# A change to a kernel

A Trainium2 kernel in raw Bass. Each change is traced through the code before it is run; then its result is given, and at the end why.

## The inputs

From the reference program:

~~~python
kernel_name = 'mk_adaln_d1_jaxref_r4_04c994'
~~~

The reference program's inputs, by name, type and shape:

~~~text
L0_attn_hidden_states: float32 [4, 512, 512]
L0_attn_Wq: float32 [512, 384]
L0_attn_Wk: float32 [512, 384]
L0_attn_Wv: float32 [512, 768]
L0_attn_Wa: float32 [512, 6]
L0_attn_Wb: float32 [512, 6]
L0_attn_Wg: float32 [512, 768]
L0_attn_Wo: float32 [768, 512]
L0_attn_conv_wq: float32 [384, 4]
L0_attn_conv_wk: float32 [384, 4]
L0_attn_conv_wv: float32 [768, 4]
L0_attn_A_log: float32 [6]
L0_attn_dt_bias: float32 [6]
L0_attn_norm_weight: float32 [128]
L0_ffn_w_gate: float32 [2048, 512]
L0_ffn_w_up: float32 [2048, 512]
L0_ffn_w_down: float32 [512, 2048]
L0_c: float32 [4, 512]
L0_wmod: float32 [512, 3072]
~~~

## The kernel

This version passes the check below. Parts that the changes do not touch are left out, as marked.

~~~python
# ... lines 1 to 3 stand in the diff
NB, SEQ, D, H, DK, DV, FF = 4, 512, 512, 6, 64, 128, 2048
NS = SEQ // 128
HEADS = [0, 2, 4, 1, 3, 5]
EPS = 1e-5
NT1 = 19
CONSTS = ["ident", "SG", "LE", "CH0", "CH1"]
def constants():
    i = np.arange(128)
    r, c = i[:, None], i[None, :]
# ... lines 13 to 44 left out
def build(nc, x, W1, cw, dtb, alog, nw, Wo, cT, wmod, wg, cst, out):
# ... lines 46 to 48 left out
    def at(off, shape, dt=f32):
        names[0] += 1
        n = 4
        for s in shape[1:]:
            n *= s
        assert off % 32 == 0 and off + n <= 229216, (off, n)
        return nc.alloc_sbuf_tensor_at(f"t{names[0]}", shape, dt, offset=off)
# ... lines 56 to 58 left out
        def new(self, shape, dt=f32):
            n = 4
            for s in shape[1:]:
                n *= s
            t = at(self.p, shape, dt)
            self.p += (n + 31) // 32 * 32
            return t
# ... lines 66 to 69 left out
    scrN = nc.dram_tensor("scrN", (NB, SEQ, D), f32).ap()
    M = Map(16384)
# ... lines 72 to 74 left out
    C = {n: cs[:, i * 128:(i + 1) * 128] for i, n in enumerate(CONSTS)}
# ... lines 76 to 81 left out
    ident = C["ident"]
# ... lines 83 to 85 left out
    modT = M.new([128, 4, 4, NB])
# ... lines 87 to 96 left out
    top = M.p
    A_ = Map(top)
    Hhi, Hlo = A_.new([128, NB, 4, SEQ], f32r), A_.new([128, NB, 4, SEQ], f32r)
# ... lines 100 to 109 left out
    P_at = [top - (4 - i) * 12288 for i in range(4)]
# ... lines 111 to 116 left out
    p_off = top - NS * 24 * 128 * 4
# ... lines 118 to 153 left out
    XB = [B_.new([128, D]) for _ in range(2)]
    Woh = B_.new([128, H, D], f32r)
    wol_off = B_.p
    Wot = B_.new([128, H, D])
    Wol = at(wol_off, [128, H, D], f32r)
    gaB = B_.new([128, 2, D])
    XN1 = [B_.new([128, D]) for _ in range(2)]
    YB = [B_.new([128, D]) for _ in range(2)]
    assert B_.p <= 229216, B_.p
# ... lines 163 to 190 stand in the diff
    def pair(i):
        return PSt[:, 2 * i:2 * i + 2, 0:384].rearrange("p a (m t) -> p a m t", m=3)
    def run(i):
# ... lines 194 to 200 stand in the diff
            sems[name] = nc.alloc_semaphore(name)
        return sems[name]
    def at_least(tok):
        return sem(tok[0]), tok[1]
    plan, count = [], {}
    def step(kind, **f):
        f["kind"] = kind
        plan.append(f)
        return f
    def tick(name, by=1):
        count[name] = count.get(name, 0) + by
        return name, count[name]
    def bc(ap, axis, shape):
        return ap.unsqueeze(axis).broadcast_to(shape)
    order = [s * 4 + b for b in range(4) for s in range(4)]
# ... lines 216 to 236 left out
    def release(i, tok):
        bank_free[i] = tok
    wh = {"n": 0, "ring": 4, "free": {}}
    def split_w(j):
        h = wh["n"] % wh["ring"]
        wh["n"] += 1
        step("split_w", j=j, h=h, free=wh["free"].get(h))
        tick("a_whi")
        tick("v_wlo")
        if j + 2 < NT1:
# ... lines 247 to 254 stand in the diff
        pairs["free"][p] = tok
    def k2_sum(half):
        p, free = take()
        step("k2", half=half, bank=4 + 2 * p, free=free)
        pfree(p, ("a_k2c", half + 1))
# ... lines 260 to 332 left out
    wh.update(n=1, ring=2, free={0: last_k, 1: last_k})
# ... lines 334 to 341 left out
        p, free = take()
# ... lines 343 to 395 left out
        for _ in range(4):
# ... lines 397 to 409 left out
        for _ in range(3):
# ... lines 411 to 413 left out
        for _ in range(3):
# ... lines 415 to 536 left out
        p, free = take()
        step(kind, u=u, p=p, free=free)
# ... lines 539 to 544 left out
    def slot_of(u):
        has_rec, has_prep, has_post, has_tail = u < 16, u < 15, 1 <= u <= 16, 2 <= u <= 17
        if has_prep:
            step("pr_exb", u=u + 1)
        if has_post:
            step("po_sq", u=u - 1)
        if has_tail:
            step("po_yg", u=u - 2)
        if has_rec:
            step("rec_x", u=u)
        if u < 14:
            step("load_u", u=u + 2)
        yield
        if has_post:
            step("po_ln", u=u - 1)
            step("po_os", u=u - 1)
        if has_prep:
            prep_1(u + 1)
        if has_rec:
            step("rec_d", u=u)
        yield
        if has_post:
            ringed("po_tr", u - 1, ("v_oz", u))
        if has_prep:
            prep_2(u + 1)
        if has_tail:
            step("po_stat", u=u - 2)
        if has_rec:
            step("rec_q", u=u)
            ringed("rec_s", u, ("v_s", u + 1))
            step("rec_o", u=u)
        if has_prep:
            step("rec_v", u=u + 1)
        yield
        if has_tail:
            step("po_xn", u=u - 2)
            if u < 16:
                step("load_xb", u=u)
        if has_post:
            ringed("po_wo", u - 1, ("v_yg", u))
        if u < 14:
            step("pr_gm", u=u + 2)
        if 1 <= u < 15:
            step("load_g", u=u + 1)
        yield
    def weave(*gens):
        gens = [g_ for g_ in gens if g_ is not None]
        while gens:
# ... lines 593 to 608 stand in the diff
    step("pr_gm", u=0)
    step("pr_exb", u=0)
    prep_1(0)
# ... lines 612 to 650 stand in the diff
        fs = []
        for jj in range(2):
            j = 2 * q + jj
            i1, i2 = gub["n"] % 4, (gub["n"] + 1) % 4
            gub["n"] += 2
            k = fcount["n"] % 4
            n = fcount["n"]
            fcount["n"] += 1
            step("gu_gate", j=j, b=b, bank=i1, free=gub["free"][i1], n=n)
            gub["free"][i1] = tick("a_si")
            for _ in range(each):
                next(nrm, None)
            step("gu_up", j=j, b=b, bank=i2, free=gub["free"][i2], n=n, f=k, ffree=f_free.get(k))
            gub["free"][i2] = tick("v_gf")
            for _ in range(each):
                next(nrm, None)
            fs.append((k, j, n))
# ... lines 668 to 677 stand in the diff
        if b == 3:
            for k, j, n in fs:
                gw_free[j % 4] = done
    gw_free = {}
# ... lines 682 to 706 stand in the diff
        return u // 4, u % 4
    def place(u):
# ... lines 709 to 726 left out
    def ho(t):
        return t[:, :, :].rearrange("p (a m) t -> p a (m t)", a=2)
# ... lines 729 to 737 stand in the diff
            for n in range(lo, hi):
                for b in range(2):
# ... lines 740 to 744 left out
        return list(vals.items())
    def sync(e):
        def load_x(n):
# ... lines 748 to 750 left out
            e.dma_start(X[n % 5][:, :], x[u % 4, (u // 4) * 128:(u // 4) * 128 + 128, :]).then_inc(sem(f"d_x{n % 5}"), 16)
# ... lines 752 to 760 left out
        for st in plan:
# ... lines 762 to 803 left out
                e.wait_ge(sem("v_gn"), 10)
                e.wait_ge(sem("v_turn"), 4)
# ... lines 806 to 821 left out
            elif kind == "load_u":
# ... lines 823 to 826 left out
                elif u >= 2:
                    e.wait_ge(sem("rec_x"), u - 1)
                    e.wait_ge(sem("pr_kq"), u - 1)
                    e.wait_ge(sem("v_prep"), u - 1)
                for tok in tiles_stored(u, 0, 9):
                    e.wait_ge(*at_least(tok))
# ... lines 833 to 836 left out
            elif kind == "load_g":
                u = st["u"]
                p, c = place(u)
                if u >= 2:
                    e.wait_ge(sem("v_oz"), u - 1)
                for tok in tiles_stored(u, 9, 15):
                    e.wait_ge(*at_least(tok))
# ... lines 844 to 854 left out
            elif kind == "load_xb":
                u = st["u"]
                p, c = place(u)
                if u >= 2:
                    e.wait_ge(sem("p_x1"), u - 1)
# ... lines 860 to 862 left out
            elif kind == "po_xn":
                u = st["u"]
                p, c = place(u)
                e.wait_ge(sem("p_x1"), u + 1)
                e.wait_ge(sem("v_xn1"), u + 1)
                for half in range(2):
                    rows = slice(64 * half, 64 * half + 64)
                    e.dma_start(scrN[2 * p + half, c * 64:c * 64 + 64, :],
                                XN1[u % 2][rows, :]).then_inc(sem(f"d_x1{u % 2}"), 16)
                    e.dma_start(scrX[2 * p + half, c * 64:c * 64 + 64, :],
                                YB[u % 2][rows, :]).then_inc(sem(f"d_x1{u % 2}"), 16)
            elif kind == "load_ff":
                e.wait_ge(*at_least(st["wait"]))
# ... lines 876 to 913 stand in the diff
        def mm(o, l, r_, start, stop):
            return e.matmul(o, l, r_, start=start, stop=stop, skip_group_check=True)
        def mm3(o, lh, ll, rh, rl, first, stop):
            mm(o, lh, rh, first, False)
            mm(o, ll, rh, False, False)
            return mm(o, lh, rl, False, stop)
        def tr(o, i, idn):
            return e.transpose(o, i, idn)
        for st in plan:
# ... lines 923 to 946 left out
                mm(bank(st["bank"])[0:4, :], fold, modn[:, r % 2, :], True, True).then_inc(sem("mod_fold"), 1)
            elif kind == "turn_x":
# ... lines 949 to 956 left out
                t.then_inc(sem("tr"), 1)
# ... lines 958 to 990 left out
            elif kind == "sums":
                bk = bank(4 + 2 * st["p"])
# ... lines 993 to 1009 left out
            elif kind == "inv_kk":
# ... lines 1011 to 1013 left out
                for m in range(3):
                    for half in range(2):
                        for par in range(2):
                            r_ = slice(64 * par, 64 * par + 64)
                            kk_ = kcols(u)[r_, m, 64 * half:64 * half + 64]
# ... lines 1019 to 1042 left out
            elif kind == "gate_pair":
                b = st["b"]
                e.wait_ge(sem("v_gn"), 10)
                if st["free"]:
                    e.wait_ge(*at_least(st["free"]))
                mm(bank(st["bank"]), selp[:, b * 128:(b + 1) * 128], gnat[:, 0, :], True, True).then_inc(sem("grow"), 1)
            elif kind == "gate_row":
# ... lines 1050 to 1055 stand in the diff
                s, w = unit(u)
                e.wait_ge(*at_least(st["free"]))
                e.wait_ge(sem("a_exb"), 2 * u + 2)
                for m in range(3):
                    tr(bank(4 + 2 * p)[:, m * 128:m * 128 + 128], EXb[:, m, :, :].rearrange("p a t -> p (a t)"), ident)
                for m in range(3):
                    t = tr(bank(5 + 2 * p)[:, m * 128:m * 128 + 128], kcols(u)[:, m, :], ident)
# ... lines 1063 to 1074 left out
            elif kind == "pr_kq":
# ... lines 1076 to 1087 left out
                t.then_inc(sem("pr_kq"), 1)
            elif kind == "rec_v":
                u = st["u"]
                if u:
                    e.wait_ge(sem("a_dl"), u)
# ... lines 1093 to 1102 left out
                e.wait_ge(sem("v_prep"), u + 1)
                if before(u):
                    e.wait_ge(sem("v_s"), before(u))
# ... lines 1106 to 1114 left out
            elif kind == "rec_d":
# ... lines 1116 to 1122 left out
                t.then_inc(sem("rec_d"), 1)
            elif kind == "rec_q":
                u = st["u"]
                pp = place(u)[0]
                if u:
                    e.wait_ge(sem("v_os"), u)
# ... lines 1129 to 1135 left out
            elif kind == "rec_s":
                u, p = st["u"], st["p"]
                e.wait_ge(*at_least(st["free"]))
                e.wait_ge(sem("a_dl"), u + 1)
# ... lines 1140 to 1146 left out
            elif kind == "rec_o":
# ... lines 1148 to 1153 left out
                t.then_inc(sem("rec_o"), 1)
            elif kind == "po_tr":
                u, p = st["u"], st["p"]
                e.wait_ge(*at_least(st["free"]))
                e.wait_ge(sem("v_os"), u + 1)
# ... lines 1159 to 1161 left out
            elif kind == "po_wo":
# ... lines 1163 to 1166 left out
                    e.wait_ge(sem("p_wo"), 3)
                for h_ in range(6):
# ... lines 1169 to 1191 stand in the diff
                w_ = j % 4
                n = 0 if kind == "gu_gate" else 1
# ... lines 1194 to 1200 stand in the diff
                            k == 0, k == 3)
# ... lines 1202 to 1209 stand in the diff
                for n, (k, j, _) in enumerate(st["fs"]):
                    t = mm3(bank(st["bank"]), FH[k][:, tk], FL[k][:, tk], Ghi[j % 4][:, 2, :], Glo[j % 4][:, 2, :],
                            n == 0, n == 1)
                t.then_inc(sem("down"), 1)
    def scalar(e):
        def act(o, i, f, **kw):
            return e.activation(o, i, f, **kw)
# ... lines 1217 to 1220 left out
        def modulate(n, i_sh, i_sc, u, bk, dst, name):
            for k in range(4):
                t = act(dst[:, k, :], bank(bk)[:, k * 128:(k + 1) * 128], ACT.Identity,
                        scale=modT[:, i_sc, k, u % 4:u % 4 + 1], bias=modT[:, i_sh, k, u % 4:u % 4 + 1])
            t.then_inc(sem(name), 1)
        wait_s = {}
        e.preload_act_table_set("silu_and_others")
        for st in plan:
# ... lines 1229 to 1242 left out
            elif kind == "mod":
                b, k = st["b"], st["k"]
                i = 4 * b + k
                e.wait_ge(sem("tr"), 4 * b + 4)
                if i == 0:
                    e.wait_ge(sem("v_turn"), 2)
                if i >= 4:
                    e.wait_ge(sem("p_lo"), i - 3)
                act(HF[k][:, :], bank(4 + k), ACT.Identity, scale=modT[:, 1, k, b:b + 1],
                    bias=modT[:, 0, k, b:b + 1]).then_inc(sem("a_mod"), 1)
                e.wait_ge(sem("a_mod"), i + 1)
                act(Hhi[:, b, k, :], HF[k][:, :], ACT.Copy).then_inc(sem("a_hi"), 1)
# ... lines 1255 to 1301 left out
            elif kind == "k_silu":
                b = st["b"]
                kk_ = kbatch(b)
                e.wait_ge(sem("v_tap"), 9 * (b + 1))
                act(kk_, kk_, ACT.Silu).then_inc(sem("a_ksi"), 1)
            elif kind == "k2_square":
                g_ = st["g"]
# ... lines 1309 to 1316 left out
            elif kind == "k2":
# ... lines 1318 to 1320 left out
                act(kq[rows, :], bank(st["bank"])[rows, :], ACT.Copy).then_inc(sem("a_k2c"), 1)
# ... lines 1322 to 1339 left out
            elif kind == "inv_kk":
# ... lines 1341 to 1345 left out
                for c in range(2):
                    q = slice(64 * c + 32, 64 * c + 64)
                    act(Am[q, s, w * 6:w * 6 + 6, :], Ab[u % 2][q, :, 0:32], ACT.Copy).then_inc(sem("a_am"), 1)
            elif kind == "merge_a":
                u, p = st["u"], st["p"]
                e.wait_ge(sem("merge_a"), u + 1)
                for c in range(2):
                    q = slice(64 * c, 64 * c + 32)
                    act(evict(u)[q, :, :], PSt[q, 4 + 2 * p + c, 0:192].rearrange("p (h t) -> p h t", h=6),
                        ACT.Copy).then_inc(sem("a_mg"), 1)
# ... lines 1356 to 1361 left out
            elif kind == "gate_pair":
                b = st["b"]
                e.wait_ge(sem("grow"), b + 1)
                act(gaB[:, b, :], bank(st["bank"]), ACT.Copy).then_inc(sem("a_grow"), 1)
# ... lines 1366 to 1373 stand in the diff
                n = st["n"]
                w_, wh_ = Wot[:, 2 * n:2 * n + 2, :], Woh[:, 2 * n:2 * n + 2, :]
# ... lines 1376 to 1380 left out
                act(w_, w_, ACT.Copy, scale=nwt[:, 0:1]).then_inc(sem("a_wo"), 1)
                e.wait_ge(sem("a_wo"), 2 * n + 1)
                act(wh_, w_, ACT.Copy).then_inc(sem("a_wo"), 1)
            elif kind == "pr_exb":
# ... lines 1385 to 1390 left out
                for dst, src in ((EXb, EGR[:, u, :]), (EXq, EX[:, 0, u, :])):
                    act(dst[:, :, :, :], bc(src.rearrange("p (a m) -> p m a", a=2), 3, [128, 3, 2, 64]),
                        ACT.Copy).then_inc(sem("a_exb"), 1)
# ... lines 1394 to 1400 left out
            elif kind == "rec_d":
                u = st["u"]
                e.wait_ge(sem("rec_d"), u + 1)
                if u:
                    e.wait_ge(sem("rec_o"), u)
                act(heads(dl[:, :, :]), pair(0), ACT.Copy).then_inc(sem("a_dl"), 1)
            elif kind == "po_sq":
                u = st["u"]
                e.wait_ge(sem("rec_o"), u + 1)
# ... lines 1410 to 1412 left out
            elif kind == "po_ln":
                u = st["u"]
                e.wait_ge(sem("v_ms"), u + 1)
                if u:
                    e.wait_ge(sem("v_os"), u)
# ... lines 1418 to 1420 left out
            elif kind == "po_tr":
                u = st["u"]
                e.wait_ge(sem("v_oz"), u + 1)
                if u:
                    e.wait_ge(sem("po_wo"), u)
                act(OZh[:, :, :], OZ[:, :, :], ACT.Copy).then_inc(sem("a_ozh"), 1)
            elif kind == "po_stat":
                u = st["u"]
                e.wait_ge(sem("v_paggr"), u + 1)
                stat(u, u, "a_p")
            elif kind == "split_ff":
# ... lines 1432 to 1478 stand in the diff
        def tt(o, a, b, op):
            return e.tensor_tensor(o, a, b, op)
        def ts(o, a, s1, s2, o1, o2):
            if s2 is None:
                return e.tensor_scalar(o, a, s1, None, o1)
            return e.tensor_scalar(o, a, s1, s2, o1, o2)
# ... lines 1485 to 1491 left out
        for st in plan:
# ... lines 1493 to 1496 left out
            elif kind == "norm":
                n = st["n"]
                if 2 <= n:
# ... lines 1500 to 1502 left out
                    if i >= 4:
                        e.wait_ge(sem("tr"), i - 3)
                    ts(XN[i % 4][:, :], X[i % 5][:, :], mv[:, u, 0:1], rs[:, u:u + 1], ALU.subtract,
                       ALU.mult).then_inc(sem("v_xn"), 1)
                if n < 16:
                    e.wait_ge(sem(f"d_x{n % 5}"), 16 * (n // 5 + 1))
# ... lines 1509 to 1517 left out
                e.tensor_copy(modn[:, r % 2, :], bank(st["bank"])).then_inc(sem("v_mod"), 1)
            elif kind == "mod_turn":
                e.wait_ge(sem("turn"), st["n"] + 1)
                dst = modT[:, st["dst"], :, :].rearrange("p k b -> p (k b)")
                if st["dst"] % 2:
                    ts(dst, bank(st["bank"])[:, 0:16], 1.0, None, ALU.add, None).then_inc(sem("v_turn"), 1)
                else:
                    e.tensor_copy(dst, bank(st["bank"])[:, 0:16]).then_inc(sem("v_turn"), 1)
# ... lines 1526 to 1531 left out
                    e.wait_ge(sem("v_gn"), 5)
                ts(sgn[:, :], src, 0.0, 2.0, ALU.is_ge, ALU.mult).then_inc(sem("v_gn"), 1)
                e.wait_ge(sem("v_gn"), k + 1)
                ts(sgn[:, :], sgn[:, :], -1.0, None, ALU.add, None).then_inc(sem("v_gn"), 1)
                e.wait_ge(sem("v_gn"), k + 2)
                tt(gnat[:, n, :], src, sgn[:, :], ALU.mult).then_inc(sem("v_gn"), 1)
                e.wait_ge(sem("v_gn"), k + 3)
                ts(gnat[:, n, :], gnat[:, n, :], 0.25, None, ALU.max, None).then_inc(sem("v_gn"), 1)
                e.wait_ge(sem("v_gn"), k + 4)
                tt(gnat[:, n, :], gnat[:, n, :], sgn[:, :], ALU.mult).then_inc(sem("v_gn"), 1)
# ... lines 1542 to 1639 left out
                e.wait_ge(sem("v_gn"), 10)
                e.wait_ge(sem("v_turn"), 4)
# ... lines 1642 to 1699 left out
                tt(Kd[u % 2][:, :, :, :], bank(5 + 2 * p)[:, 0:384].rearrange("p (m a t) -> p m a t", m=3, a=2), decay, ALU.mult).then_inc(sem("v_kd"), 1)
# ... lines 1701 to 1705 left out
                   U[u % 2][:, 0:3, :].rearrange("p m t -> p (m t)"), ALU.mult).then_inc(sem("v_prep"), 1)
            elif kind == "pr_kq":
                u, p = st["u"], st["p"]
                e.wait_ge(sem("pr_kq"), u + 1)
                if u >= 2:
                    e.wait_ge(sem("v_ms"), u - 1)
# ... lines 1712 to 1716 left out
                    e.wait_ge(sem("rec_o"), u - 1)
# ... lines 1718 to 1729 left out
                    e.wait_ge(sem("rec_d"), u)
# ... lines 1731 to 1737 left out
                tt(heads(S[:, 6 * pp:6 * pp + 6, :]), heads(Sg[:, :, :]), pair(2 + p), ALU.add).then_inc(sem("v_s"), 1)
            elif kind == "po_sq":
# ... lines 1740 to 1743 left out
                e.tensor_reduce(ssq[:, u % 2, :], O2[:, :, :], mybir.AxisListType.X, ALU.add).then_inc(sem("v_red"), 1)
                e.wait_ge(sem("v_red"), u + 1)
                e.wait_ge(sem("v_qn"), u + 1)
                tt(ssq[:, u % 2, :], ssq[:, u % 2, :], QN[:, u % 2, :], ALU.add).then_inc(sem("v_ms"), 1)
            elif kind == "po_os":
# ... lines 1749 to 1752 left out
                tt(heads(OS[:, :, :]), pair(1), bc(rso[:, :].rearrange("p (a m) -> p a m", a=2), 3, [128, 2, 3, 128]),
                   ALU.mult).then_inc(sem("v_os"), 1)
            elif kind == "po_tr":
# ... lines 1756 to 1760 left out
                tt(OZ[:, :, :].rearrange("p h t -> p (h t)"), run(2 + p), UG[u % 2][:, :, :].rearrange("p h t -> p (h t)"),
                   ALU.mult).then_inc(sem("v_oz"), 1)
            elif kind == "po_wo":
                yg_at[st["u"]] = st["p"]
            elif kind == "po_yg":
                u = st["u"]
                e.wait_ge(sem("po_wo"), u + 1)
                if u == 0:
                    e.wait_ge(sem("a_grow"), 2)
                if u >= 2:
                    e.wait_ge(sem(f"d_x1{u % 2}"), 64 * (u // 2))
                tt(YB[u % 2][:, :], bank(4 + 2 * yg_at[u]), gaB[:, place(u)[0], :], ALU.mult).then_inc(sem("v_yg"), 1)
            elif kind == "po_stat":
                u = st["u"]
                e.wait_ge(sem("p_x1"), u + 1)
                stats(u, u % 2, YB[u % 2][:, :], u, "v_p")
            elif kind == "po_xn":
                u = st["u"]
                e.wait_ge(sem("a_p"), 2 * u + 2)
                if u >= 2:
                    e.wait_ge(sem(f"d_x1{u % 2}"), 64 * (u // 2))
                ts(XN1[u % 2][:, :], YB[u % 2][:, :], mv[:, u, 0:1], rs[:, u:u + 1], ALU.subtract,
                   ALU.mult).then_inc(sem("v_xn1"), 1)
            elif kind == "split_ff":
                j = st["j"]
                if st.get("free"):
                    e.wait_ge(*at_least(st["free"]))
# ... lines 1788 to 1827 stand in the diff
                e.wait_ge(sem("a_si"), n + 1)
                if n:
                    e.wait_ge(sem("v_fl"), n)
# ... lines 1831 to 1858 stand in the diff
            if newest:
                e.wait_ge(*at_least(newest[0]))
        def signal(ins, name):
            done[name] = done.get(name, 0) + 1
            newest[:] = [(name, done[name])]
            ins.then_inc(sem(name), 1)
        for st in plan:
# ... lines 1866 to 1871 left out
            elif kind == "inv_gm":
                u = st["u"]
                if u == 0:
                    e.wait_ge(sem("v_g"), 1)
                    e.wait_ge(sem("tr"), 16)
# ... lines 1877 to 1914 left out
            elif kind == "pr_gm":
# ... lines 1916 to 1925 left out
                if u:
                    e.wait_ge(sem("pr_kq"), u)
                in_order()
                signal(e.tensor_tensor(Q2[:, :, :], U[u % 2][:, 0:3, :], U[u % 2][:, 0:3, :], ALU.mult), "p_q2")
            elif kind == "rec_x":
                u = st["u"]
                pp = place(u)[0]
                if before(u):
                    e.wait_ge(sem("v_s"), before(u))
                else:
                    e.wait_ge(sem("p_zero"), 1)
                if u:
                    e.wait_ge(sem("v_s"), u)
# ... lines 1939 to 1943 left out
            elif kind == "po_tr":
                u = st["u"]
                e.wait_ge(sem("a_ozh"), u + 1)
                if u:
                    e.wait_ge(sem("po_wo"), u)
                in_order()
                signal(e.tensor_tensor(OZl[:, :, :], OZ[:, :, :], OZh[:, :, :].bitcast(f32), ALU.subtract), "p_ozl")
            elif kind == "po_yg":
                u = st["u"]
                e.wait_ge(sem("v_yg"), u + 1)
# ... lines 1954 to 1982 stand in the diff
        def _(e):
            sync(e)
# ... lines 1985 to 1998 left out
def kernel(**inputs):
# ... lines 2000 to 2013 left out
    down = v["L0_ffn_w_down"].T.reshape(16, 128, 1, D)
# ... lines 2015 to 2037 left out
~~~

## The check

Each version is built for the chip and then run in the instruction-level simulator with its race detector on. The run must end, and the outputs must be finite and agree with the reference within bounds. A version can fail by a data race, a semaphore race, a deadlock, NaN or inf, wrong values, a read of memory that it has not written, or a refusal by the build. The simulator fills memory that was never written with NaN and refuses most reads of bytes that still belong to an earlier tile. The race detector takes semaphore waits and drains, with what follows from them, as order. Queue order serves between TensorE's matmuls and transposes, except in the row-tile case below; on another engine it does not order a compute instruction's write after an earlier compute instruction's read, whatever the distance. It also counts as data races, when nothing orders them, two engines on one PSUM bank and 32-partition quadrant, reads included; two matmuls from different row tiles of one tiling mode into one bank and quadrant; and two Pool instructions in which different Q7 cores both read or both write the same 16 partitions, the cores being counted from each operand's start partition. A wait on an engine's compute instruction covers its earlier compute instructions. Most reads of SBUF or PSUM bytes last written under another tensor's name are refused, padding included.

## Change 1, to the kernel above

~~~diff
--- before.py
+++ after.py
@@ -1,3 +1,4 @@
+import itertools
 import numpy as np
 import concourse.bass as bass
 from concourse import mybir
@@ -163,28 +164,36 @@
     yb_off = B_.p - 8192
     c0 = Map(p_off - 3 * NB * SEQ * 4)
     SI = [c0.new([128, 512]) for _ in range(2)]
-    gbB = c0.new([128, NB, D])
-    XC = [c0.new([128, D]) for _ in range(2)]
-    yacc2 = c0.new([128, 4, D])
-    assert c0.p <= p_off
+    GF = c0.new([128, 512])
+    hf_off = c0.p
+    HF2 = [c0.new([128, 4, 128]) for _ in range(2)]
+    f_off = [c0.p + i * 2048 for i in range(7)]
+    assert f_off[6] + 2048 <= p_off
     c0 = Map(p_off)
     Graw = c0.new([128, 3, 512])
-    Gb = [c0.new([128, 3, 512], f32r) for _ in range(3)]
-    yacc = at(c0.p, [128, 12, D])
-    assert c0.p + 12 * 2048 <= top
+    Gb = [c0.new([128, 3, 512], f32r) for _ in range(4)]
+    f_off.append(c0.p)
+    y1_off = [c0.p + 2048, c0.p + 4096]
+    c0.p = P_at[3]
+    YA0 = [c0.new([128, D]) for _ in range(4)]
+    y1_off += [c0.p, c0.p + 2048]
+    assert c0.p + 4096 <= top
+    FH = [at(o_, [128, 512], f32r) for o_ in f_off[0:4]]
+    FL = [at(o_, [128, 512], f32r) for o_ in f_off[4:8]]
+    YA1 = [at(o_, [128, D]) for o_ in y1_off]
     c0 = Map(a_after_h)
-    hfc_off = c0.p
-    HFC = [c0.new([128, 4, 128]) for _ in range(2)]
-    XC += [at(hfc_off + i * 2048, [128, D]) for i in range(2)]
-    FH = [c0.new([128, 512], f32r) for _ in range(4)]
-    FL = [c0.new([128, 512], f32r) for _ in range(4)]
-    GF = c0.new([128, 512])
-    Gb += [c0.new([128, 3, 512], f32r) for _ in range(5)]
+    Gb += [c0.new([128, 3, 512], f32r) for _ in range(4)]
+    YA = YA0 + YA1 + [c0.new([128, D]) for _ in range(8)]
+    gbB = c0.new([128, NB, D])
+    XC = [at(hf_off + i * 2048, [128, D]) for i in range(2)] + [c0.new([128, D]) for _ in range(2)]
     assert c0.p <= 229216, c0.p
     Ghi, Glo = [Gb[0], Gb[2], Gb[4], Gb[6]], [Gb[1], Gb[3], Gb[5], Gb[7]]
-    XF = [yacc[:, i, :] for i in range(6)]
-    def ya(u):
-        return yacc[:, u, :] if u < 12 else yacc2[:, u - 12, :]
+    CT = [(0, 0), (0, 1), (0, 2), (1, 0), (1, 1), (0, 3), (1, 2), (1, 3)]
+    CT += [(2, 0), (2, 1), (2, 2), (3, 0), (3, 1), (3, 2), (2, 3), (3, 3)]
+    XF = [at(f_off[n], [128, D]) for n in range(8)]
+    XF += [at(top + 24576 + 2048 * s_ if b_ == 2 else y1_off[s_], [128, D]) for b_, s_ in CT[8:]]
+    def ya(b, s):
+        return YA[4 * b + s][:, :]
     PSt = nc.alloc_psum_tensor("ps", [128, 8, 512], f32)
     def bank(i):
         return PSt[:, i, :]
@@ -194,7 +203,6 @@
         return PSt[:, 2 * i:2 * i + 2, :].rearrange("p a t -> p (a t)")[:, 0:768]
     def heads(t):
         return t.rearrange("p (a m) t -> p a m t", a=2)
-    HF0 = [at(top + 8192 + i * 2048, [128, 4, 128]) for i in range(2)]
     sems = {}
     def sem(name):
         if name not in sems:
@@ -247,8 +255,9 @@
             step("load_w", j=j + 2)
         return h
     pairs = {"n": 0, "free": [("a_mod", 16), ("a_mod", 16)]}
+    last_pair = None
     def take():
-        p = pairs["n"] % 2
+        p = pairs["n"] % 2 if last_pair is None else last_pair
         pairs["n"] += 1
         return p, pairs["free"][p]
     def pfree(p, tok):
@@ -593,16 +602,13 @@
             for g_ in list(gens):
                 if next(g_, "end") == "end":
                     gens.remove(g_)
-    def norm_step(first, total, n):
-        step("norm_c", n=n, first=first, total=total)
-    def first_norms():
-        for n in range(8):
-            norm_step(0, 4, n)
-            if n == 6:
-                for b in range(NB):
-                    p, free = take()
-                    step("gate_row", n=1, b=b, bank=4 + 2 * p, free=free)
-                    pfree(p, tick("a_grow"))
+    def norms():
+        for n in range(17):
+            if n < 16:
+                step("c_turn", n=n, bank=norm_bank + n % 2, free=norm_free if n < 2 else None)
+                step("c_mod", n=n, bank=norm_bank + n % 2)
+            if n:
+                step("c_split", n=n - 1)
             yield
     sb = setup_b()
     next(sb)
@@ -612,39 +618,32 @@
     step("pr_gm", u=1)
     prep_2(0)
     step("rec_v", u=0)
-    f_gen = None
+    nrm = None
     for u in range(18):
-        weave(slot_of(u), sb if u == 0 else None, f_gen, f_gen)
+        weave(slot_of(u), sb if u == 0 else None, *[itertools.islice(nrm, 4) if nrm else None for _ in range(2)])
         if u == 8:
             step("load_ff", j=0, wait=("rec_d", 9))
         if u == 10:
             step("split_ff", j=0)
             step("load_ff", j=1, wait=("v_glo", 1))
+        if u == 13:
+            step("split_ff", j=1)
+        if u == 14:
+            for n in (0, 1, 2, 3, 4, 6, 8, 9, 10, 11, 12):
+                step("load_xf", n=n)
         if u == 15:
-            for n in range(6):
+            for n in (5, 7, 13):
                 step("load_xf", n=n)
-            f_gen = first_norms()
-    pair_end = list(pairs["free"])
-    step("phase_c")
+            last_pair = pairs["n"] % 2
+            norm_bank, norm_free = 6 - 2 * last_pair, pairs["free"][1 - last_pair]
+            nrm = norms()
+    for n in (14, 15):
+        step("load_xf", n=n)
     step("table", set="silu_and_others")
-    low_c = [0, 1, 2, 3]
-    def norm_rest():
-        step("load_xc", n=6, r=0, wait=None)
-        step("load_xc", n=7, r=1, wait=None)
-        for n in range(16):
-            norm_step(4, 12, n)
-            if n >= 4:
-                low_c.append(n)
-            if n >= 3 and n + 5 < 16:
-                step("load_xc", n=n + 5, r=(n + 5) % 2, wait=("norm_tr", 4 + n))
-            yield
-    nrm = norm_rest()
-    next(nrm)
-    next(nrm)
-    step("split_ff", j=1)
     NG = 8
-    gub = {"n": 0, "free": {0: ("v_os", 16), 1: ("v_os", 16), 2: ("v_cmod", 2), 3: ("a_cmod", 2)}}
-    yb = {"n": 0, "ring": 2, "free": {0: pair_end, 1: pair_end}}
+    gub = {"n": 0, "free": {0: ("a_dl", 16), 1: ("a_dl", 16), 2: ("v_os", 16), 3: ("v_os", 16)}}
+    down_banks = [4 + 2 * last_pair, 5 + 2 * last_pair, norm_bank, norm_bank + 1]
+    yb = {"n": 0, "ring": 2, "free": [("v_yg", 16), ("v_yg", 16), ("v_cmod", 8), ("a_cmod", 8)]}
     fcount = {"n": 0}
     f_free = {}
     def gate_up(q, b, each):
@@ -668,10 +667,13 @@
         return fs
     def down(q, b, fs):
         for s in range(4):
+            if q == NG - 1:
+                step("load_xo", b=b, s=s)
+                step("out_pre", b=b, s=s)
             i = yb["n"] % yb["ring"]
             yb["n"] += 1
-            step("down", q=q, b=b, s=s, fs=fs, bank=4 + i, free=yb["free"][i])
-            yb["free"][i] = [tick("v_y")]
+            step("down", q=q, b=b, s=s, fs=fs, bank=down_banks[i], free=yb["free"][i])
+            yb["free"][i] = tick("v_y")
         done = ("down", count["v_y"])
         for k, j, n in fs:
             f_free[k] = done
@@ -682,25 +684,25 @@
     pend = None
     for q in range(NG):
         for b in range(4):
-            if q == 0 and b:
-                while 4 * b + 3 not in low_c:
-                    next(nrm)
-            fs = gate_up(q, b, 0 if q else 1 if b else 2)
+            fs = gate_up(q, b, 0 if q or b > 1 else 1)
+            if q == 0 and b == 1:
+                for _ in nrm:
+                    pass
             if pend is not None:
                 down(*pend)
             pend = (q, b, fs)
-            if q == NG - 1:
-                for s in range(4):
-                    step("load_xo", b=b, s=s)
             if b == 1 and q + 1 < NG:
                 for j in (2 * q + 2, 2 * q + 3):
                     step("load_ff", j=j, wait=("v_glo", j))
                     step("split_ff", j=j, free=gw_free.get(j % 4))
-            if q == 0 and b == 3:
-                for _ in nrm:
-                    pass
+            if q == 0 and b == 2:
                 yb.update(ring=4, n=2)
-                yb["free"].update({2: [("p_clo", 12)], 3: [("p_clo", 12)]})
+            if q == 1 and b == 2:
+                for i in range(4):
+                    y = yb["n"] % 4
+                    yb["n"] += 1
+                    step("gate_row", b=i, bank=down_banks[y], free=yb["free"][y])
+                    yb["free"][y] = tick("a_grow")
     down(*pend)
     step("end")
     def unit(u):
@@ -729,9 +731,22 @@
     def ff_ready(j):
         return "v_glo", j + 1
     def h_ready(b):
-        return ("v_clo", 4) if b == 0 else ("p_clo", 4 * b)
-    def xf_src(i):
-        return XF[i] if i < 6 else XC[i % 2][:, :]
+        last = max(n for n in range(16) if CT[n][0] == b)
+        return ("p_clo", last // 2 + 1), ("v_clo", (last + 1) // 2)
+    xf_order = [0, 1, 2, 3, 4, 6, 8, 9, 10, 11, 12, 5, 7, 13, 14, 15]
+    def xf_loaded(n):
+        name = n % 5
+        at_ = [i for i in xf_order if i % 5 == name].index(n) + 1
+        return sem(f"d_x{name}"), 16 * ((15 - name) // 5 + 1 + at_)
+    def all_posted(e):
+        e.wait_ge(sem("po_wo"), 16)
+        e.wait_ge(sem("p_x1"), 16)
+        e.wait_ge(sem("v_xn1"), 16)
+        for n in range(2):
+            e.wait_ge(sem(f"d_x1{n}"), 512)
+    def norm_out(n):
+        b, s = CT[n]
+        return Hhi[:, b, :, s * 128:s * 128 + 128], Hlo[:, b, :, s * 128:s * 128 + 128]
     def tiles_stored(u, lo, hi):
         vals = {}
         if u < 2:
@@ -876,38 +891,29 @@
                 e.dma_start(Graw[:, :, :], wg[st["j"]]).then_inc(sem("d_ff"), 16)
             elif kind == "load_xf":
                 n = st["n"]
-                v = order[n]
-                sv, bv = v // 4, v % 4
-                e.wait_ge(sem("rec_d"), 12)
-                e.wait_ge(sem("d_x10"), 64 * (2 * sv + bv // 2 + 1))
-                e.wait_ge(sem("d_x11"), 64 * (2 * sv + bv // 2 + 1))
-                e.dma_start(XF[n], scrN[bv, sv * 128:sv * 128 + 128, :]).then_inc(sem("d_xf"), 16)
-            elif kind == "phase_c":
-                e.wait_ge(sem("po_wo"), 16)
-                e.wait_ge(sem("norm_tr"), 2)
-                e.wait_ge(sem("a_p"), 32)
-                e.wait_ge(sem("v_yg"), 16)
-                e.wait_ge(sem("p_x1"), 16)
-                for n in range(2):
-                    e.wait_ge(sem(f"d_x1{n}"), 512)
-            elif kind == "load_xc":
-                n = st["n"]
-                if st["wait"]:
-                    e.wait_ge(*at_least(st["wait"]))
-                e.dma_start(XC[n % 2][:, :], scrN[order[n] % 4, order[n] // 4 * 128:order[n] // 4 * 128 + 128, :]).then_inc(sem(f"d_xc{n % 2}"), 16)
+                b, s = CT[n]
+                if n == 0:
+                    e.wait_ge(sem("pr_kq"), 16)
+                    e.wait_ge(sem("v_kd"), 16)
+                    e.wait_ge(sem("rec_d"), 12)
+                if n == 13:
+                    e.wait_ge(sem("rec_d"), 16)
+                for c in range(2):
+                    e.wait_ge(sem(f"d_x1{c}"), 64 * (2 * s + b // 2 + 1))
+                e.dma_start(XF[n][:, :], scrN[b, s * 128:s * 128 + 128, :]).then_inc(sem(f"d_x{n % 5}"), 16)
             elif kind == "load_xo":
                 k = 4 * st["b"] + st["s"]
                 i = k % 4
                 if k >= 4:
                     e.wait_ge(sem("out_x"), k - 3)
                 else:
-                    e.wait_ge(sem("p_clo"), 12)
+                    e.wait_ge(sem("p_clo"), 8)
+                    e.wait_ge(sem("v_clo"), 8)
                 e.dma_start(XC[i][:, :], scrX[st["b"], st["s"] * 128:st["s"] * 128 + 128, :]).then_inc(sem(f"d_xc{i}"), 16)
             elif kind == "down" and st["q"] == NG - 1:
-                u = st["s"] * 4 + st["b"]
-                k = 4 * st["b"] + st["s"]
-                e.wait_ge(sem("out_x"), k + 1)
-                e.dma_start(out[st["b"], st["s"] * 128:(st["s"] + 1) * 128, :], ya(u)).then_inc(sem("d_out"), 16)
+                b, s = st["b"], st["s"]
+                e.wait_ge(sem("out_x"), 4 * b + s + 1)
+                e.dma_start(out[b, s * 128:(s + 1) * 128, :], ya(b, s)).then_inc(sem("d_out"), 16)
             elif kind == "end":
                 e.wait_ge(sem("d_out"), 256)
     def tensor(e):
@@ -1050,6 +1056,7 @@
                 b = st["b"]
                 if st["free"]:
                     e.wait_ge(*at_least(st["free"]))
+                e.wait_ge(sem("v_gn"), 10)
                 mm(bank(st["bank"]), sel[:, b * 128:(b + 1) * 128], gnat[:, 1, :], True, True).then_inc(sem("grow"), 1)
             elif kind == "pr_tr":
                 u, p = st["u"], st["p"]
@@ -1169,23 +1176,16 @@
                     t = mm3(bank(4 + 2 * p), OZh[:, h_, :], OZl[:, h_, :], Woh[:, h_, :], Wol[:, h_, :], h_ == 0,
                             h_ == 5)
                 t.then_inc(sem("po_wo"), 1)
-            elif kind == "norm_c" and st["n"] >= 2 and st["n"] - 2 < st["total"]:
-                i = st["first"] + st["n"] - 2
-                if i < 6:
-                    e.wait_ge(sem("d_xf"), 96)
+            elif kind == "c_turn":
+                n = st["n"]
+                e.wait_ge(*xf_loaded(n))
+                if n < 2:
+                    e.wait_ge(*at_least(st["free"]))
                 else:
-                    e.wait_ge(sem(f"d_xc{i % 2}"), 16 * ((i - 6) // 2 + 1))
-                if i < 2:
-                    e.wait_ge(sem("v_os"), 16)
-                elif i in (4, 5):
-                    for tok in pair_end:
-                        e.wait_ge(*at_least(tok))
-                else:
-                    e.wait_ge(sem("v_cmod" if i % 2 == 0 else "a_cmod"), i // 2)
-                bk = (2 if i < 4 else 6) + i % 2
+                    e.wait_ge(sem("a_cmod" if n % 2 else "v_cmod"), n // 2)
                 for k in range(4):
                     kk_ = slice(k * 128, (k + 1) * 128)
-                    t = tr(bank(bk)[:, kk_], xf_src(i)[:, kk_], ident)
+                    t = tr(bank(st["bank"])[:, kk_], XF[n][:, kk_], ident)
                 t.then_inc(sem("norm_tr"), 1)
             elif kind in ("gu_gate", "gu_up"):
                 j, b = st["j"], st["b"]
@@ -1194,7 +1194,8 @@
                 e.wait_ge(*at_least(st["free"]))
                 if n == 0:
                     e.wait_ge(*at_least(ff_ready(j)))
-                    e.wait_ge(*at_least(h_ready(b)))
+                    for tok in h_ready(b):
+                        e.wait_ge(*at_least(tok))
                 for k in range(4):
                     kk_ = slice(k * 128, (k + 1) * 128)
                     t = mm3(bank(st["bank"]), Ghi[w_][:, n, kk_], Glo[w_][:, n, kk_], Hhi[:, b, k, :], Hlo[:, b, k, :],
@@ -1202,8 +1203,7 @@
                 t.then_inc(sem(kind), 1)
             elif kind == "down":
                 s = st["s"]
-                for tok in st["free"]:
-                    e.wait_ge(*at_least(tok))
+                e.wait_ge(*at_least(st["free"]))
                 if s == 0:
                     e.wait_ge(sem("v_fl"), st["fs"][1][2] + 1)
                 tk = slice(s * 128, (s + 1) * 128)
@@ -1366,8 +1366,7 @@
             elif kind == "gate_row":
                 b = st["b"]
                 if b == 0:
-                    e.wait_ge(sem("rec_o"), 16)
-                    e.wait_ge(sem("v_prep"), 16)
+                    all_posted(e)
                 e.wait_ge(sem("grow"), 2 + b + 1)
                 act(gbB[:, b, :], bank(st["bank"]), ACT.Copy).then_inc(sem("a_grow"), 1)
             elif kind == "split_wo":
@@ -1432,47 +1431,48 @@
                 j = st["j"]
                 if st.get("free"):
                     e.wait_ge(*at_least(st["free"]))
+                if j < 2:
+                    e.wait_ge(sem("rec_d"), (8, 12)[j])
+                elif j == 2:
+                    all_posted(e)
                 e.wait_ge(sem("d_ff"), 16 * (j + 1))
                 act(Ghi[j % 4][:, :, :], Graw[:, :, :], ACT.Copy).then_inc(sem("a_ghi"), 1)
-            elif kind == "phase_c":
-                e.wait_ge(sem("po_wo"), 16)
-                e.wait_ge(sem("norm_tr"), 2)
-                e.wait_ge(sem("v_yg"), 16)
-                e.wait_ge(sem("v_paggr"), 16)
-                e.wait_ge(sem("p_x1"), 16)
-                for n in range(2):
-                    e.wait_ge(sem(f"d_x1{n}"), 512)
-            elif kind == "norm_c" and st["n"] >= 3 and st["n"] - 3 < st["total"]:
-                i = st["first"] + st["n"] - 3
-                u = order[i]
-                hf = HF0[i % 2] if i < 4 else HFC[i % 2]
-                c = (u // 4) * 128
-                if i == 0:
+            elif kind == "c_mod" and st["n"] % 2:
+                n = st["n"]
+                b = CT[n][0]
+                e.wait_ge(sem("norm_tr"), n + 1)
+                if n == 1:
                     e.wait_ge(sem("v_turn"), 4)
+                    e.wait_ge(sem("v_kd"), 16)
+                else:
+                    e.wait_ge(sem("v_clo"), n // 2)
+                modulate(n, 2, 3, b, st["bank"], HF2[n % 2], "a_cmod")
+            elif kind == "c_split":
+                n = st["n"]
+                if n == 0:
                     e.wait_ge(sem("rec_o"), 16)
                     e.wait_ge(sem("v_s"), 16)
-                    e.wait_ge(sem("v_prep"), 16)
-                if i % 2:
-                    e.wait_ge(sem("norm_tr"), i + 1)
-                    if 2 <= i < 4:
-                        e.wait_ge(sem("v_clo"), i - 1)
-                    elif i >= 6:
-                        e.wait_ge(sem("p_clo"), i - 5)
-                    modulate(i, 2, 3, u, (2 if i < 4 else 6) + i % 2, hf, "a_cmod")
-                    e.wait_ge(sem("a_cmod"), i // 2 + 1)
-                else:
-                    e.wait_ge(sem("v_cmod"), i // 2 + 1)
-                act(Hhi[:, u % 4, :, c:c + 128], hf[:, :, :], ACT.Copy).then_inc(sem("a_chi"), 1)
+                elif n == 8:
+                    e.wait_ge(sem("v_oz"), 16)
+                    e.wait_ge(sem("v_ms"), 16)
+                elif n == 11:
+                    e.wait_ge(sem("norm_tr"), 15)
+                e.wait_ge(sem("a_cmod" if n % 2 else "v_cmod"), n // 2 + 1)
+                act(norm_out(n)[0], HF2[n % 2][:, :, :], ACT.Copy).then_inc(sem("a_chi"), 1)
             elif kind == "gu_gate":
                 n = st["n"]
                 e.wait_ge(sem("gu_gate"), n + 1)
                 if n >= 2:
                     e.wait_ge(sem("v_gf"), n - 1)
+                else:
+                    e.wait_ge(sem("v_kd"), 16)
                 act(SI[n % 2][:, :], bank(st["bank"]), ACT.Silu).then_inc(sem("a_si"), 1)
             elif kind == "gu_up":
                 n = st["n"]
                 if st["ffree"]:
                     e.wait_ge(*at_least(st["ffree"]))
+                else:
+                    e.wait_ge(sem("norm_tr"), 8)
                 e.wait_ge(sem("v_gf"), n + 1)
                 act(FH[st["f"]][:, :], GF[:, :], ACT.Copy).then_inc(sem("a_fh"), 1)
     def vector(e):
@@ -1788,40 +1788,24 @@
                 e.wait_ge(sem("a_ghi"), j + 1)
                 tt(Glo[j % 4][:, :, :], Graw[:, :, :], Ghi[j % 4][:, :, :].bitcast(f32),
                    ALU.subtract).then_inc(sem("v_glo"), 1)
-            elif kind == "phase_c":
-                e.wait_ge(sem("po_wo"), 16)
-                e.wait_ge(sem("norm_tr"), 2)
-                e.wait_ge(sem("a_p"), 32)
-                e.wait_ge(sem("p_x1"), 16)
-                for n in range(2):
-                    e.wait_ge(sem(f"d_x1{n}"), 512)
-            elif kind == "norm_c":
+            elif kind == "c_split" and st["n"] % 2:
                 n = st["n"]
-                if n >= 4 and st["first"] == 0:
-                    i = n - 4
-                    u = order[i]
-                    c = (u // 4) * 128
-                    e.wait_ge(sem("a_chi"), i + 1)
-                    tt(Hlo[:, u % 4, :, c:c + 128], HF0[i % 2][:, :, :], Hhi[:, u % 4, :, c:c + 128].bitcast(f32),
-                       ALU.subtract).then_inc(sem("v_clo"), 1)
-                if n >= 3 and n - 3 < st["total"] and n % 2:
-                    i = st["first"] + n - 3
-                    u = order[i]
-                    hf = HF0[i % 2] if i < 4 else HFC[i % 2]
-                    if i == 0:
-                        e.wait_ge(sem("v_turn"), 4)
-                        e.wait_ge(sem("rec_o"), 16)
-                        e.wait_ge(sem("v_s"), 16)
-                    elif i == 2:
-                        e.wait_ge(sem("v_clo"), 1)
-                    elif i >= 6:
-                        e.wait_ge(sem("p_clo"), i - 5)
-                    e.wait_ge(sem("norm_tr"), i + 1)
-                    bk = (2 if i < 4 else 6) + i % 2
-                    for k in range(4):
-                        t = ts(hf[:, k, :], bank(bk)[:, k * 128:(k + 1) * 128], modT[:, 3, k, u % 4:u % 4 + 1],
-                               modT[:, 2, k, u % 4:u % 4 + 1], ALU.mult, ALU.add)
-                    t.then_inc(sem("v_cmod"), 1)
+                hi, lo = norm_out(n)
+                e.wait_ge(sem("a_chi"), n + 1)
+                tt(lo, HF2[n % 2][:, :, :], hi.bitcast(f32), ALU.subtract).then_inc(sem("v_clo"), 1)
+            elif kind == "c_mod" and st["n"] % 2 == 0:
+                n = st["n"]
+                b = CT[n][0]
+                e.wait_ge(sem("norm_tr"), n + 1)
+                if n == 0:
+                    e.wait_ge(sem("v_turn"), 4)
+                    e.wait_ge(sem("v_kd"), 16)
+                else:
+                    e.wait_ge(sem("p_clo"), n // 2)
+                for k in range(4):
+                    t = ts(HF2[n % 2][:, k, :], bank(st["bank"])[:, k * 128:(k + 1) * 128], modT[:, 3, k, b:b + 1],
+                           modT[:, 2, k, b:b + 1], ALU.mult, ALU.add)
+                t.then_inc(sem("v_cmod"), 1)
             elif kind == "gu_up":
                 n = st["n"]
                 e.wait_ge(sem("gu_up"), n + 1)
@@ -1831,28 +1815,30 @@
                 tt(GF[:, :], bank(st["bank"]), SI[n % 2][:, :], ALU.mult).then_inc(sem("v_gf"), 1)
                 if st["ffree"]:
                     e.wait_ge(*at_least(st["ffree"]))
+                else:
+                    e.wait_ge(sem("norm_tr"), 8)
                 e.wait_ge(sem("a_fh"), n + 1)
                 tt(FL[st["f"]][:, :], GF[:, :], FH[st["f"]][:, :].bitcast(f32), ALU.subtract).then_inc(sem("v_fl"), 1)
             elif kind == "down":
                 q, b, s = st["q"], st["b"], st["s"]
-                u = s * 4 + b
-                e.wait_ge(sem("down"), 16 * q + 4 * b + s + 1)
+                k = 4 * b + s
+                e.wait_ge(sem("down"), 16 * q + k + 1)
                 if q == 0:
-                    if b == 0 and s == 0:
-                        e.wait_ge(sem("norm_tr"), 6)
-                    e.tensor_copy(ya(u), bank(st["bank"])).then_inc(sem("v_y"), 1)
+                    if k == 0:
+                        e.wait_ge(sem("rec_d"), 16)
+                    elif k == 4:
+                        e.wait_ge(sem("norm_tr"), 16)
+                    elif k == 8:
+                        all_posted(e)
+                    e.tensor_copy(ya(b, s), bank(st["bank"])).then_inc(sem("v_y"), 1)
+                elif q < NG - 1:
+                    e.wait_ge(sem("v_y"), 16 * (q - 1) + k + 1)
+                    tt(ya(b, s), bank(st["bank"]), ya(b, s), ALU.add).then_inc(sem("v_y"), 1)
                 else:
-                    e.wait_ge(sem("v_y"), 16 * (q - 1) + 4 * b + s + 1)
-                    tt(ya(u), bank(st["bank"]), ya(u), ALU.add).then_inc(sem("v_y"), 1)
-                if q == NG - 1:
-                    k = 4 * b + s
+                    e.wait_ge(sem("p_out"), 2 * k + 2)
+                    tt(XC[k % 4][:, :], bank(st["bank"]), gbB[:, b, :], ALU.mult).then_inc(sem("v_y"), 1)
                     e.wait_ge(sem("v_y"), 16 * q + k + 1)
-                    tt(ya(u), ya(u), gbB[:, b, :], ALU.mult).then_inc(sem("v_yo"), 1)
-                    if u == 15:
-                        e.wait_ge(sem("v_yo"), 16)
-                        e.wait_ge(sem("out_x"), 15)
-                        e.wait_ge(sem(f"d_xc{k % 4}"), 16 * (k // 4 + 1) + (80 if k % 4 < 2 else 0))
-                        tt(ya(u), ya(u), XC[k % 4][:, :], ALU.add).then_inc(sem("out_x"), 1)
+                    tt(ya(b, s), ya(b, s), XC[k % 4][:, :], ALU.add).then_inc(sem("out_x"), 1)
     def gpsimd(e):
         done, newest = {}, []
         def in_order():
@@ -1954,29 +1940,23 @@
                 e.wait_ge(sem(f"d_xb{u % 2}"), 32 * (u // 2 + 1))
                 in_order()
                 signal(e.tensor_tensor(YB[u % 2][:, :], YB[u % 2][:, :], XB[u % 2][:, :], ALU.add), "p_x1")
-            elif kind == "phase_c":
-                e.wait_ge(sem("po_wo"), 16)
-                e.wait_ge(sem("norm_tr"), 2)
-                e.wait_ge(sem("a_p"), 32)
-                e.wait_ge(sem("v_yg"), 16)
-                for n in range(2):
-                    e.wait_ge(sem(f"d_x1{n}"), 512)
-            elif kind == "norm_c" and st["n"] >= 4 and st["first"]:
-                i = st["first"] + st["n"] - 4
-                u = order[i]
-                c = (u // 4) * 128
-                e.wait_ge(sem("a_chi"), i + 1)
+            elif kind == "c_split" and st["n"] % 2 == 0:
+                n = st["n"]
+                hi, lo = norm_out(n)
+                e.wait_ge(sem("a_chi"), n + 1)
                 in_order()
-                signal(e.tensor_tensor(Hlo[:, u % 4, :, c:c + 128], HFC[i % 2][:, :, :],
-                                Hhi[:, u % 4, :, c:c + 128].bitcast(f32), ALU.subtract), "p_clo")
-            elif kind == "down" and st["q"] == NG - 1:
+                signal(e.tensor_tensor(lo, HF2[n % 2][:, :, :], hi.bitcast(f32), ALU.subtract), "p_clo")
+            elif kind == "out_pre":
                 b, s = st["b"], st["s"]
-                u, k = s * 4 + b, 4 * b + s
-                if u < 15:
-                    e.wait_ge(sem("v_yo"), k + 1)
-                    e.wait_ge(sem(f"d_xc{k % 4}"), 16 * (k // 4 + 1) + (80 if k % 4 < 2 else 0))
-                    in_order()
-                    signal(e.tensor_tensor(ya(u), ya(u), XC[k % 4][:, :], ALU.add), "out_x")
+                k = 4 * b + s
+                e.wait_ge(sem("v_y"), 16 * (NG - 2) + k + 1)
+                if k == 0:
+                    e.wait_ge(sem("a_grow"), 6)
+                in_order()
+                signal(e.tensor_tensor(ya(b, s), ya(b, s), gbB[:, b, :], ALU.mult), "p_out")
+                e.wait_ge(sem(f"d_xc{k % 4}"), 16 * (k // 4 + 1))
+                in_order()
+                signal(e.tensor_tensor(ya(b, s), ya(b, s), XC[k % 4][:, :], ALU.add), "p_out")
     final = {"proj": n_proj, "merge_b": 16, "a_cout": count["a_cout"], "a_mg": count["a_mg"], "v_mg": count["v_mg"]}
     with nc.Block() as block:
         @block.sync
~~~

### Trace

1. The diff, in order.
 - An itertools import.
 - Phase C memory is laid out anew: SI, GF, HF2, `f_off`, eight Gb tiles, YA, gbB, XC, `CT`, and XF with eight tiles over FH/FL and eight at `top + 24576 + 2048 * s_` or `y1_off[s_]`. HF0 goes.
 - `take()` gains `last_pair`.
 - `norms()` emits c_turn, c_mod and c_split, and is woven into slots 16 and 17.
 - load_xf steps are placed after slots 14 and 15 and after the loop. phase_c goes.
 - The free tokens of the gate/up and down banks change; gate_row moves to q=1; `out_pre` is new.
 - `h_ready` is rewritten, and new helpers are `xf_loaded`, `all_posted` and `norm_out`.
 - The sync, tensor, scalar, vector and gpsimd handlers follow. Semaphores: d_x0..4, d_x1*, norm_tr, v_cmod, a_cmod, a_chi, v_clo, p_clo, p_out, out_x, v_y.

2. Placement of XF. Hhi starts at `top` with shape [128, 4, 4, 512] in 4-byte elements, so one b takes 8192 bytes and Hhi[3] spans top+24576 to top+32768. `CT[8:]` is n=8 (2,0), 9 (2,1), 10 (2,2), 11 (3,0), 12 (3,1), 13 (3,2), 14 (2,3), 15 (3,3). XF[8], XF[9], XF[10] and XF[14] thus fill Hhi[3] exactly. The first norm that writes Hhi[3] is n=11. Could it overwrite XF[14] before the transpose reads it? Scalar has `elif n == 11: e.wait_ge(sem("norm_tr"), 15)`, and the fifteenth norm_tr is c_turn 14. That overwrite is guarded, and the guard is a forward wait that needs its own trace.

3. XF load counts. For n=14 the name is 4. The residue-4 entries of `xf_order` are 4, 9, 14, so `at_` is 3; the base is (15-4)//5+1 = 3, giving d_x4 >= 96. Norm units 4, 9 and 14 of the first phase make three increments of 16, and load_xf 4, 9, 14 make three more. The count can be reached only when load_xf 14 lands.

4. Weaving. `nrm` is set after slot 15. In each of slots 16 and 17, two `itertools.islice(nrm, 4)` objects share it, and weave takes one item from each per round, after the slot's own part. Slot 16 takes n=0,1 / 2,3 / 4,5 / 6,7. Slot 17 takes n=8,9 in round 1, 10,11 in round 2, 12,13 in round 3, 14,15 in round 4. An exhausted islice takes nothing extra. Iteration n emits c_turn n, c_mod n, then c_split n-1, so c_split 11 comes in iteration 12, in round 3 of slot 17.

5. Slot 17's own parts: has_tail is true (2 <= 17 <= 17), has_post and has_rec are false. Round 1 emits po_yg 15, round 3 emits po_stat 15 (ahead of iteration 12), and round 4 emits po_xn 15 (ahead of iteration 14). In plan order: po_stat 15, iteration 12 with c_split 11, iteration 13, po_xn 15, iterations 14 and 15, and after the loop load_xf 14 and 15.

6. Early norm trips. c_turn 0 and 1 wait for `norm_free`; c_turn 2 waits v_cmod 1, c_turn 3 a_cmod 1. Vector's c_mod 2 waits p_clo 1, from c_split 0 on gpsimd, which stands in iteration 1, ahead of it. Scalar's c_mod 3 waits v_clo 1, from c_split 1 in iteration 2. This ring of two moves forward.

7. Can c_turn 13 and 14 pass while scalar is held at c_split 11? c_turn 13 waits a_cmod 6, and c_mod 11 is the sixth odd one, in iteration 11, so it has been issued. c_turn 14 waits v_cmod 7, from c_mod 12 on vector, which stands ahead of vector's c_split 11 and waits norm_tr 13 and p_clo 6 (c_split 10). Those are available. The bank ring does not block. The other wait of c_turn 14 is `xf_loaded(14)`.

8. load_xf 14 has b=2, s=3. It waits d_x10 and d_x11 for 64*(2*3 + 2//2 + 1) = 512. Each po_xn gives four increments of 16 on `d_x1{u % 2}`, so 64 per unit; eight odd units reach 512 only with u=15. Both plan order on sync and this count require po_xn 15's DMAs. Sync's po_xn 15 waits `v_xn1` for 16.

9. The sixteenth v_xn1 comes from vector's po_xn 15. Its own inputs are a_p 32 (scalar's po_stat 15, ahead of c_split 11, so not held) and earlier stores. Vector, however, reaches po_xn 15 only after every earlier step of its stream. Among these is `c_split` with n=11, which is odd and so belongs to vector: `e.wait_ge(sem("a_chi"), n + 1)`, that is 12.

10. a_chi 12 is incremented by scalar's c_split 11, behind norm_tr 15. Is there another increment of a_chi? The printed scalar code has one per c_split, n=0..15, in order, so 12 means n=11. Is there another increment of norm_tr? Only one per c_turn, so 15 means c_turn 14. The cycle closes:
 - vector at c_split 11 waits a_chi 12;
 - scalar at c_split 11 waits norm_tr 15;
 - tensor at c_turn 14 waits d_x4 96;
 - sync, at po_xn 15 ahead of load_xf 14, waits v_xn1 16;
 - v_xn1 16 stands behind vector's c_split 11.
 Each engine follows its own stream in order; the Trainium skill describes VectorE and ScalarE queues as strict FIFO, and a semaphore wait holds the sequencer behind it.

11. Would XF loads placed earlier break the cycle? After slot 14 the list is 0-4, 6, 8-12, and after slot 15 it is 5, 7, 13. Entry 5 is (0,3), needing 64*7 = 448, reachable without unit 15. Only 14 and 15 need 512, and they stand after the loop. Nothing breaks the cycle.

12. Remaining places, briefly. YA tiles: at q=0, k=4 vector waits norm_tr 16, which covers XF under `y1_off`. FH/FL wait norm_tr 8, covering XF[0..7]. In `out_pre` gpsimd multiplies SBUF operands only, and the PSUM read stays on vector, which is legal. XC reuse waits out_x k-3. The loads after slot 14 overlay phase B buffers behind pr_kq 16, v_kd 16 and rec_d 12; many of those buffer placements are left out, so a race there cannot be settled.

13. Weighing. The wait cycle follows from printed lines and holds on every schedule, since it depends on plan order and exact counts. A race in the overlay is only possible. The forecast is a stop in round 3 of slot 17, with four engines waiting on each other.

Verdict before the run: it deadlocks (chance of passing: 3 in 100).

### Result

The version failed with a semaphore race.

~~~text
SemaphoreRace: PE (I-5354) waits for semaphore $100 d_x0 >= 80, which can be met by SP (I-832) (incremented it to 80) and also by SP (I-856) (incremented it to 96): on hardware the wait may pass after either.
~~~

## Trying a fix

The PE wait for `d_x0` >= 80 is c_turn 0: `xf_loaded(0)` gives 16 * (4 + 1). Four x loads leave 64, SP's load_xf 0 makes 80 and load_xf 10, next of residue 0 in `xf_order`, makes 96. Both are issued after slot 14 and nothing orders load_xf 10 after load_xf 0's completion or after the wait, so early increments of one can fill in for the other. The change's `.then_inc(sem(f"d_x{n % 5}"), 16)` brought this in; `d_x1` to `d_x4` share the slip. Waits must count whole groups: three, issued after slot 14, after slot 15 and after the loop. The deadlock of steps 8 to 10 stands behind it. Iteration 12 must follow po_xn 15; taking only four iterations in slot 17 does that, and `gate_up` already draws the rest.

~~~diff
--- before.py
+++ after.py
@@ -621,5 +621,6 @@
     nrm = None
     for u in range(18):
-        weave(slot_of(u), sb if u == 0 else None, *[itertools.islice(nrm, 4) if nrm else None for _ in range(2)])
+        each_norm = 2 if u == 17 else 4
+        weave(slot_of(u), sb if u == 0 else None, *[itertools.islice(nrm, each_norm) if nrm else None for _ in range(2)])
         if u == 8:
             step("load_ff", j=0, wait=("rec_d", 9))
@@ -734,9 +735,10 @@
         last = max(n for n in range(16) if CT[n][0] == b)
         return ("p_clo", last // 2 + 1), ("v_clo", (last + 1) // 2)
-    xf_order = [0, 1, 2, 3, 4, 6, 8, 9, 10, 11, 12, 5, 7, 13, 14, 15]
+    xf_parts = [(0, 1, 2, 3, 4, 6, 8, 9, 10, 11, 12), (5, 7, 13), (14, 15)]
+    def xf_part(n):
+        return [n in part for part in xf_parts].index(True)
     def xf_loaded(n):
-        name = n % 5
-        at_ = [i for i in xf_order if i % 5 == name].index(n) + 1
-        return sem(f"d_x{name}"), 16 * ((15 - name) // 5 + 1 + at_)
+        name = xf_part(n)
+        return sem(f"d_x{name}"), 16 * ((15 - name) // 5 + 1 + len(xf_parts[name]))
     def all_posted(e):
         e.wait_ge(sem("po_wo"), 16)
@@ -901,5 +903,5 @@
                 for c in range(2):
                     e.wait_ge(sem(f"d_x1{c}"), 64 * (2 * s + b // 2 + 1))
-                e.dma_start(XF[n][:, :], scrN[b, s * 128:s * 128 + 128, :]).then_inc(sem(f"d_x{n % 5}"), 16)
+                e.dma_start(XF[n][:, :], scrN[b, s * 128:s * 128 + 128, :]).then_inc(sem(f"d_x{xf_part(n)}"), 16)
             elif kind == "load_xo":
                 k = 4 * st["b"] + st["s"]
~~~

The new totals are 240, 96 and 80, each reached only by a whole group. Vector now meets po_xn 15 before c_split 11. While scalar waits there for `norm_tr` 15, tensor can run the first gate and up products and reach c_turn 14, whose bank token c_mod 12 supplies. The group waits reach back to no later step. The remaining risk is the new overlay of memory, whose old tenants stand in left-out lines: a data race there may have been hidden. Chance of passing: 70 in 100.

The patched version passed the check.

The check met no semaphore race, deadlock or data race in the patched version, which was not run on a chip. Neither half was tested alone, so the deadlock stays traced, not run. This is a cure, with some order beyond need: c_turn 0 waits for eleven loads, c_turn 5 also for load_xf 13. Norms 12 to 15 leave slot 17. Ahead of c_turn 14 stands a second gate product too, which does not wait for it.

## Why change 1 failed

A wait for part of a semaphore's total proves nothing about one DMA while another that increments it is in flight and nothing orders that other one after the first's completion or after the wait; the Trainium skill's page "DMA: Bandwidth & Descriptors" reports stale data on trn2 from this. A chip could thus transpose an `XF[0]` that has not fully arrived. Before the change, the six loads on `d_xf` were awaited together at 96, and `load_xc` from n=8 on waited for a `norm_tr` count that followed the earlier load of its name.

The trace in hindsight. Step 3 asked too little. It computed only the last count of one name, d_x4 >= 96 for n=14, which no partial sum can reach, and left the first counts unasked. Step 6 then took c_turn 0 as waiting for `norm_free` and passed over `e.wait_ge(*xf_loaded(n))`. Putting `xf_loaded(0)` beside `xf_order`, where 10 is the next entry of residue 0 with no wait for load 0 between, would have shown the race.

The wait cycle of steps 8 to 10 recounts correctly. It was not run, because the check stopped at the race, which is met earlier. Step 13 ranked the cycle first without asking what an earlier wait does.

The patched version does not have the cycle. Slot 17 takes iterations 8 to 11 only, so vector's po_xn 15 stands ahead of its c_split 11, and load_xf 14 can be issued while scalar waits for `norm_tr` 15.

To carry over. When several DMAs in flight increment one semaphore, check the wait for the first and middle loads as well as the last: only the total of all that may be in flight is safe to wait for, unless something orders each later one after the earlier one's completion or after the wait.
